# Reordering of the TensorE products inside the narrow edge loop: node sums, attribute sums, adjacency counts and their accumulation flags

A Trainium2 kernel in raw Bass, reviewed for correctness before it was run.

## The reference

~~~python
import numpy as np
import jax
import jax.numpy as jnp
def _softmax(x, axis=-1):
    return jax.nn.softmax(x, axis=axis)
def _gelu(x):
    return jax.nn.gelu(x, approximate=True)
def _silu(x):
    return jax.nn.silu(x)
def _sigmoid(x):
    return jax.nn.sigmoid(x)
def _layernorm(x, axis=-1, eps=1e-05):
    m = jnp.mean(x, axis=axis, keepdims=True)
    v = jnp.var(x, axis=axis, keepdims=True)
    return (x - m) / jnp.sqrt(v + eps)
def _scatter_add(tgt, idx, src, axis=0):
    return tgt.at[idx].add(src)
def _segment_sum(src, seg, n):
    return jax.ops.segment_sum(src, seg, n)
kernel_name = 'mk_gnn_resnorm_d2_gnn_r32_e9491b'
def setup_inputs(seed: int=0):
    np.random.seed(seed)
    _w = jnp.asarray
    def _rec_inputs():
        import jax
        import jax.numpy as jnp
        _gk = jax.random.key(seed)
        x = -0.000202 + 1 * jax.random.normal(jax.random.fold_in(_gk, 1), (3125, 128), jnp.float32)
        _s = jax.random.randint(jax.random.fold_in(_gk, 2), (25000,), 0, 3125, jnp.int32)
        _d = jax.random.randint(jax.random.fold_in(_gk, 3), (25000,), 0, 3125, jnp.int32)
        _loop = jnp.arange(3125, dtype=jnp.int32)
        src = jnp.concatenate([_s, _d, _loop])
        dst = jnp.concatenate([_d, _s, _loop])
        _o = jnp.argsort(dst, stable=True)
        src = src[_o]
        dst = dst[_o]
        edge_attr_128 = -8.513e-05 + 0.999844 * jax.random.normal(jax.random.fold_in(_gk, 12), (53125, 128), jnp.float32)
        edge_type_32 = jax.random.randint(jax.random.fold_in(_gk, 13), (53125,), 0, 32, jnp.int32)
        edge_weight1 = jax.random.uniform(jax.random.fold_in(_gk, 14), (53125, 1), jnp.float32, 0.0, 0.999998)
        return (x, src, dst, edge_attr_128, edge_type_32, edge_weight1)
    x, src, dst, edge_attr_128, edge_type_32, edge_weight1 = _rec_inputs()
    def _L0_gnn_setup():
        import jax, jax.numpy as jnp
        import numpy as np
        N_NODES = 50000
        N_EDGES = 15625
        IN_FEAT = 128
        OUT_FEAT = 128
        NUM_RELS = 32
        NUM_BASES = 8
        key = jax.random.key(seed)
        ks = jax.random.split(key, 8)
        h = jax.random.normal(ks[0], (N_NODES, IN_FEAT), dtype=jnp.float32)
        src = jax.random.randint(ks[1], (N_EDGES,), 0, N_NODES, dtype=jnp.int32)
        dst = jax.random.randint(ks[2], (N_EDGES,), 0, N_NODES, dtype=jnp.int32)
        etype = jax.random.randint(ks[3], (N_EDGES,), 0, NUM_RELS, dtype=jnp.int32)
        norm = jax.random.uniform(ks[4], (N_EDGES, 1), dtype=jnp.float32)
        weight = jax.random.normal(ks[5], (NUM_BASES, IN_FEAT, OUT_FEAT), dtype=jnp.float32) * 0.05
        w_comp = jax.random.normal(ks[6], (NUM_RELS, NUM_BASES), dtype=jnp.float32) * 0.3
        bias_param = jax.random.normal(ks[7], (OUT_FEAT,), dtype=jnp.float32) * 0.05
        return {'h': h, 'src': src, 'dst': dst, 'etype': etype, 'norm': norm, 'weight': weight, 'w_comp': w_comp, 'bias_param': bias_param}
    _L0_gnn_all = _L0_gnn_setup()
    _L0_gnn_in = {k: v for k, v in _L0_gnn_all.items() if k in ('weight', 'w_comp', 'bias_param')}
    del _L0_gnn_all
    def _L1_gnn_setup():
        import jax, jax.numpy as jnp
        import numpy as np
        N_NODES = 50000
        N_EDGES = 20000
        EMB = 128
        BN_EPS = 1e-05
        key = jax.random.key(seed)
        ks = jax.random.split(key, 8)
        node_feat = jax.random.normal(ks[0], (N_NODES, EMB), dtype=jnp.float32)
        edge_feat = jax.random.normal(ks[1], (N_EDGES, EMB), dtype=jnp.float32)
        src = jax.random.randint(ks[2], (N_EDGES,), 0, N_NODES, dtype=jnp.int64)
        dst = jax.random.randint(ks[3], (N_EDGES,), 0, N_NODES, dtype=jnp.int64)
        eps = jnp.zeros((1,), dtype=jnp.float32)
        W1 = jax.random.normal(ks[4], (EMB, 2 * EMB), dtype=jnp.float32) * (1.0 / np.sqrt(EMB))
        b1 = jnp.zeros((2 * EMB,), dtype=jnp.float32)
        gamma = jnp.ones((2 * EMB,), dtype=jnp.float32)
        beta = jnp.zeros((2 * EMB,), dtype=jnp.float32)
        W2 = jax.random.normal(ks[5], (2 * EMB, EMB), dtype=jnp.float32) * (1.0 / np.sqrt(2 * EMB))
        b2 = jnp.zeros((EMB,), dtype=jnp.float32)
        return {'node_feat': node_feat, 'edge_feat': edge_feat, 'src': src, 'dst': dst, 'eps': eps, 'W1': W1, 'b1': b1, 'gamma': gamma, 'beta': beta, 'W2': W2, 'b2': b2}
    _L1_gnn_all = _L1_gnn_setup()
    _L1_gnn_in = {k: v for k, v in _L1_gnn_all.items() if k in ('eps', 'W1', 'b1', 'gamma', 'beta', 'W2', 'b2')}
    del _L1_gnn_all
    return {'x': x, 'src': src, 'dst': dst, 'edge_attr_128': edge_attr_128, 'edge_type_32': edge_type_32, 'edge_weight1': edge_weight1, 'L0_gnn_weight': _L0_gnn_in['weight'], 'L0_gnn_w_comp': _L0_gnn_in['w_comp'], 'L0_gnn_bias_param': _L0_gnn_in['bias_param'], 'L1_gnn_eps': _L1_gnn_in['eps'], 'L1_gnn_W1': _L1_gnn_in['W1'], 'L1_gnn_b1': _L1_gnn_in['b1'], 'L1_gnn_gamma': _L1_gnn_in['gamma'], 'L1_gnn_beta': _L1_gnn_in['beta'], 'L1_gnn_W2': _L1_gnn_in['W2'], 'L1_gnn_b2': _L1_gnn_in['b2']}
def reference(x, src, dst, edge_attr_128, edge_type_32, edge_weight1, L0_gnn_weight, L0_gnn_w_comp, L0_gnn_bias_param, L1_gnn_eps, L1_gnn_W1, L1_gnn_b1, L1_gnn_gamma, L1_gnn_beta, L1_gnn_W2, L1_gnn_b2):
    import jax
    import jax.numpy as jnp
    def _L0_gnn_ref(h, src, dst, etype, norm, weight, w_comp, bias_param):
        import jax, jax.numpy as jnp
        import numpy as np
        N_NODES = 50000
        N_EDGES = 15625
        IN_FEAT = 128
        OUT_FEAT = 128
        NUM_RELS = 32
        NUM_BASES = 8
        hsrc = h[src]
        coef = w_comp[etype]
        msg = jnp.zeros((hsrc.shape[0], weight.shape[2]), dtype=h.dtype)
        for b in range(weight.shape[0]):
            msg = msg + hsrc @ weight[b] * coef[:, b][:, None]
        msg = msg * norm
        node_repr = jax.ops.segment_sum(msg, dst, num_segments=h.shape[0])
        node_repr = node_repr + bias_param
        return jax.nn.relu(node_repr)
    def _L1_gnn_ref(node_feat, edge_feat, src, dst, eps, W1, b1, gamma, beta, W2, b2):
        import jax, jax.numpy as jnp
        import numpy as np
        N_NODES = 50000
        N_EDGES = 20000
        EMB = 128
        BN_EPS = 1e-05
        msg = node_feat[src] + edge_feat
        neigh = jax.ops.segment_sum(msg, dst, num_segments=node_feat.shape[0])
        rst = (1.0 + eps[0]) * node_feat + neigh
        h = rst @ W1 + b1
        mean = jnp.mean(h, axis=0)
        var = jnp.var(h, axis=0)
        h = (h - mean) * jax.lax.rsqrt(var + BN_EPS) * gamma + beta
        h = jax.nn.relu(h)
        out = h @ W2 + b2
        return out
    x = _layernorm(x + _L0_gnn_ref(x, src, dst, edge_type_32, edge_weight1, L0_gnn_weight, L0_gnn_w_comp, L0_gnn_bias_param), axis=-1)
    x = _layernorm(x + _L1_gnn_ref(x, edge_attr_128, src, dst, L1_gnn_eps, L1_gnn_W1, L1_gnn_b1, L1_gnn_gamma, L1_gnn_beta, L1_gnn_W2, L1_gnn_b2), axis=-1)
    return x
_drawn_inputs = setup_inputs
def setup_inputs(seed=0):
    import zlib
    import numpy as np
    out = dict(_drawn_inputs(seed))
    spreads = {'L1_gnn_b1': (0.0, 0.1),
     'L1_gnn_gamma': (1.0, 0.2),
     'L1_gnn_beta': (0.0, 0.1),
     'L1_gnn_b2': (0.0, 0.1)}
    factors = {}
    for name, (base, spread) in spreads.items():
        noise = np.random.default_rng([zlib.crc32(name.encode()), seed]).standard_normal(out[name].shape)
        drawn = base * np.exp(spread * noise) if base else spread * noise
        out[name] = jnp.asarray(drawn.astype(out[name].dtype))
    for name, factor in factors.items():
        out[name] = (out[name] * factor).astype(out[name].dtype)
    return out
~~~

## The kernel before

This version passed the check below.

Parts that the change does not touch are left out, as marked.

~~~python
from contextlib import ExitStack
import concourse.bass as bass
from concourse import mybir
F32 = mybir.dt.float32
F16 = mybir.dt.float16
BF16 = mybir.dt.bfloat16
I32 = mybir.dt.int32
ALU = mybir.AluOpType
ACT = mybir.ActivationFunctionType
AX_X = mybir.AxisListType.X
AX_XY = mybir.AxisListType.XY
ENGINE = mybir.EngineType
P = 128
WIN = 20
FRONT = 12
SHIFT = 5
BACK = WIN - SHIFT
GROUP = 8
UNIT = 2
RING = 4
PAIR = 2
KEYRING = 6
SLOTS = 4
SPREAD = 144
SPAN = 132
FILLED = 96
BLOCK = 2
CHUNK = 512
LN_EPS = 1e-5
BN_EPS = 1e-5
def gnn_resnorm_kernel(nc, x, src, dst, edge_attr, etype, norm, weight, w_comp, bias0,
                       eps, w1, b1, gamma, beta, w2, b2, out):
    N, F = x.shape
    E = src.shape[0]
    B = weight.shape[0]
    R = w_comp.shape[0]
    H = w1.shape[1]
    assert F == P and H == 2 * P and R == 32
    T = -(-E // P)
    U = T // UNIT
    GU = GROUP // UNIT
    COUPLES = U // 2
    FRESH = E - (T - 1) * P
    TQ = T // 4
    assert T == 4 * TQ and T % (GROUP * RING) == 0 and 0 < FRESH <= P
    GROUPS = T // GROUP
    NP = N + WIN - 1
    WIDE = 125
    WIDES = -(-N // WIDE)
    assert WIDES * WIDE <= NP and 4 * WIDE <= 512
    CHUNKS = N // CHUNK
    REST = N - CHUNKS * CHUNK
    CT = CHUNK // P
    assert CHUNKS % 2 == 0 and 0 < REST <= P
    QUADS = TQ // 4
    STEPS = QUADS // 2
    EVEN = N // 16 * 16
    MOST = TQ // 16 * 16
    assert TQ == 8 * STEPS and 0 < MOST < TQ - 1 and EVEN < N and 32 * B <= 512
    HIGHS = -(-N // P)
    KEYS = HIGHS * WIN
    FAR = 4096.0
    PAIRS = GROUPS // PAIR
    BLOCKS = PAIRS // BLOCK
    PITCH = HIGHS * BACK + 1
    assert SHIFT <= FRONT <= BACK and PITCH % 2 == 0
    assert PAIR * GROUP * P <= 2048 and KEYS <= 512 and FAR > KEYS and BLOCKS % 2 == 1
    PU = PAIR * GU
    RU = RING * GU
# ... lines 70 to 72 left out
    PART_TILES = (4, 4, 4, 4, 2, 2, 2)
    LOOPED = len(PART_TILES)
    PART_AT = tuple(sum(PART_TILES[:k]) for k in range(LOOPED + 1))
    LATE_AT = PART_AT[LOOPED] * P
    PARTS = tuple((PART_AT[k] * P, PART_TILES[k] * P) for k in range(LOOPED))
    PARTS += ((LATE_AT, CHUNKS * CHUNK - LATE_AT), (CHUNKS * CHUNK, REST))
    LATE = (LOOPED, LOOPED + 1)
    assert max(PART_TILES) == CT and all(n % 2 == 0 for n in PART_TILES) and 0 < N - LATE_AT <= 512
    PART_OF = [(k, h - first // P) for h in range(HIGHS) for k, (first, n) in enumerate(PARTS)
               if first <= h * P < first + n]
    TWINS = 3
    def done_unit(k):
        return -(-(PART_AT[k + 1] * P * E) // (N * UNIT * P)) + 2
    def counted(u):
        return max(0, min(U, 5 * (u + 1) // 4))
    def store_step(p):
        couple = min(w for w in range(COUPLES + 1) if counted(2 * w - 1) >= (p + 1) * PU)
        return couple // 2
    FIRST = [-(-(done_unit(k) + 2) // 2) * 2 for k in range(LOOPED)]
    AGG_AT = [FIRST[k] + PART_TILES[k] for k in range(LOOPED)]
    BACK_AT, ROOT_AT, TURN_AT, KEEP_AT = 1, 3, 8, 9
    RESIDUAL, NORM, SPLIT, OWN = 0, 2, 3, 5
    LONG = [k for k in range(LOOPED) if PART_TILES[k] == CT]
    SHORT = [k for k in range(LOOPED) if PART_TILES[k] < CT]
    DONE_CHECKS = []
# ... lines 98 to 106 left out
    ALL_COUNTED = min(w for w in range(COUPLES) if counted(2 * w) == U)
    NEARS, FARS, COEFS = 2, 2, 5
    RUN_TILES = CT * SPREAD
    FREE_COEF = -(-RUN_TILES // (GROUP * B))
    LEAD = 3
    FILL_COUNT = 6
# ... lines 113 to 155 left out
    RUNS, REACHED = plan_runs()
    NRUNS = len(RUNS)
    RUN_AT = {run[0]: n for n, run in enumerate(RUNS)}
    LAST_RUNS = [(b, PART_AT[REACHED[b]]) for b in range(BLOCKS)]
    FILLED_BLOCKS = sorted(sorted(range(BLOCKS), key=lambda b: (LAST_RUNS[b][1], b))[:FILL_COUNT])
# ... lines 161 to 169 left out
    TAIL = spaced(FILLED_BLOCKS, [])
    LOAD_ORDER = TAIL + [b for b in range(BLOCKS) if b not in TAIL]
    TAIL = spaced(LOAD_ORDER, TAIL)
    FINALS = [(b, LAST_RUNS[b][1], PART_AT[LOOPED]) for b in TAIL[:FILL_COUNT]]
    FINALS += [(b, PART_AT[LOOPED] if b in FILLED_BLOCKS else LAST_RUNS[b][1], HIGHS) for b in TAIL[FILL_COUNT:]]
    assert all(first < last for _, first, last in FINALS) and len(FINALS) == FILL_COUNT + BLOCKS
    FINAL_BANKS = (7, 3, 4, 6, 5, 1)
    HALF_CHUNK = CHUNK // 2
    PIECES = ((0, HALF_CHUNK), (HALF_CHUNK, HALF_CHUNK))
    PIECES += tuple((k * CHUNK, CHUNK) for k in range(1, CHUNKS)) + ((CHUNKS * CHUNK, REST),)
    OUT_BANKS = (4, 5, 6, 7, 2, 3, 0, 1)
# ... lines 181 to 190 left out
    adjacency = nc.dram_tensor("adjacency", (P, PAIRS, HIGHS * SPREAD), F16, kind="Internal").ap()
    x1_table = nc.dram_tensor("x1_table", (N, F), F32, kind="Internal").ap()
    with ExitStack() as ctx:
        def sb(name, shape, dt=F32):
            return ctx.enter_context(nc.sbuf_tensor(name, shape, dt))
        def sem(name):
            return ctx.enter_context(nc.semaphore(name))
        attrs = sb("attrs", [P, 2 * GROUP, F])
        weighted_flat = sb("weighted", [P, 2 * GROUP * B * WIN])
        WIDTHS, STARTS = (FRONT, BACK), (0, SHIFT)
        HALF = GROUP // 2
        def weighted_tiles(s, i):
            lo = s * HALF * B * sum(WIDTHS) + i * HALF * B * WIDTHS[0]
            return weighted_flat[:, lo:lo + HALF * B * WIDTHS[i]].rearrange("p (t b n) -> p t b n", b=B, n=WIDTHS[i])
# ... lines 205 to 224 left out
        TWIN_AT = 20 * P + 2 * T + 32 * TQ
# ... lines 226 to 238 left out
        STEP_AT = T * B - 2 * P
# ... lines 240 to 269 left out
        LOW_AT = KEYRING * UNIT * PITCH // 2
# ... lines 271 to 273 left out
        LOW = RING * GROUP * F
        W_AT = LOW + T
        OUT_AT = W_AT + B * F
# ... lines 277 to 282 left out
        hot_flat = sb("hot", [P, 2 * GROUP * WIN])
        def hot_tiles(s, i):
            lo = s * HALF * sum(WIDTHS) + i * HALF * WIDTHS[0]
            return hot_flat[:, lo:lo + HALF * WIDTHS[i]].rearrange("p (t n) -> p t n", n=WIDTHS[i])
# ... lines 287 to 311 left out
        LAST_TILES = HIGHS - CHUNKS * CT + 2 * CT
        RUN_WIDTH, LAST_WIDTH = 2 * CT * SPREAD // 2, LAST_TILES * SPREAD // 2
# ... lines 314 to 349 left out
        psum = ctx.enter_context(nc.psum_tensor("psum", [P, 8, 512], F32))
        def unit_psum(u):
            return psum[:, u // 2 % 3, u % 2 * (B + 1) * WIN:(u % 2 + 1) * (B + 1) * WIN].rearrange("p (b n) -> p b n", n=WIN)
        def wide_psum(b):
            return psum[:, b // 4, (b % 4) * WIDE:(b % 4 + 1) * WIDE]
        def adj_psum(u):
            return psum[:, 3 + u % 3, 0:KEYS]
        def adj_counts(u):
            return adj_psum(u).rearrange("p (h n) -> p h n", n=WIN)
        def pair_counts(p):
# ... lines 360 to 498 left out
        def _(sp):
            for s in range(2):
                sp.sem_inc(x1_out[s], 16)
            def load_rows(rows, ap, signal, spare=None):
# ... lines 503 to 510 left out
                else:
                    sp.dma_start(rows[TQ - 1:TQ, 3, P - FRESH:P],
                                 ap[E - FRESH:E].rearrange("(t e) -> t e", t=1)).then_inc(signal, 16)
                    sp.dma_start(rows[TQ - 1:TQ, 3, 0:P - FRESH].unsqueeze(2), spare).then_inc(signal, 16)
            load_rows(src_rows, src, src_in)
            load_rows(dst_rows, dst, rows_in, dst[E - FRESH:E - FRESH + 1].partition_broadcast(P - FRESH).unsqueeze(0))
# ... lines 517 to 526 left out
            with sp.If(wide < 1):
                def load_attrs(g):
                    if g >= 2:
                        sp.wait_ge(sums_mm, (g - 1) * GU // 2)
                    lo = g % 2 * GROUP
                    own = GROUP - 1 if g + 1 == GROUPS else GROUP
                    sp.dma_start(attrs[:, lo:lo + own, :],
                                 attr_tiles[:, g * GROUP:g * GROUP + own, :]).then_inc(attrs_in[g % 2], 16)
                    if own < GROUP:
                        sp.dma_start(attrs[:, lo + own, :], edge_attr[last_edges, :]).then_inc(attrs_in[g % 2], 16)
                def store_adjacency(p):
                    sp.wait_ge(counts_copied, (p + 1) * PU)
                    sp.dma_start(adjacency[:, p:p + 1, :].rearrange("p g n -> p (g n)"),
                                 adj_ring[:, p % 2, :]).then_inc(adj_out[p % 2], 16)
                def load_late_rows_of_x():
                    sp.wait_ge(sums_mm, COUPLES - GU // 2)
                    first, n = PARTS[LOOPED]
                    sp.dma_start(chunk_row(1, LOOPED).rearrange("p (t f) -> p t f", f=F),
# ... lines 545 to 566 left out
                def load_last(b):
# ... lines 568 to 578 left out
                    elif place == 12:
                        sp.wait_ge(counts_mm, U)
                    else:
                        sp.wait_ge(sums_mm, COUPLES)
                    sp.dma_start(last_buffer(b), counts_of(b, LAST_RUNS[b][1], HIGHS)).then_inc(last_in[place], 16)
                load_attrs(0)
                load_attrs(1)
# ... lines 586 to 600 left out
            with sp.Else():
                def load_attr(t, rows):
                    wait_alone(sp, wide_tile[0], t + 1)
                    sp.dma_start(attrs[:, 0, :], rows).then_inc(wide_attr, 16)
                with sp.Fori(0, T - 1) as t:
                    load_attr(t, edge_attr[bass.ds(t * P, P), :])
# ... lines 607 to 640 left out
        def _(pool):
# ... lines 642 to 646 left out
            IMPRECISE = dict(allow_small_or_imprecise_dtypes=True)
# ... lines 648 to 659 left out
            def gather_unit(u):
                if u >= RU + 4:
                    pool.wait_ge(added, u - RU - 2)
                for t in range(u * UNIT, (u + 1) * UNIT):
                    if u >= RU:
                        pool.wait_ge(tiles_read, t - RU * UNIT + 1)
                    pool.indirect_dma_start(
                        gathered[:, t % (RING * GROUP), :], None, x[:, :],
                        bass.IndirectOffsetOnAxis(src_i[:, t:t + 1], 0)).then_inc(gather_in[u % RU], 16)
            pool.wait_ge(src_i_ready, 1)
            for u in range(RU):
                if u >= RU // 2:
                    pool.wait_ge(coef_mm, QUADS * (u + 1 - RU // 2) // (RU // 2))
                gather_unit(u)
            wide = read_flag(pool, ENGINE.Pool)
# ... lines 675 to 677 left out
            with pool.Else():
                for s in range(RU):
                    pool.wait_ge(gather_in[s], 16 * UNIT)
                for r, table in enumerate((x, x1_table)):
                    if r == 1:
# ... lines 683 to 690 left out
        def _(act):
# ... lines 692 to 695 left out
            nc.scalar.activation(quad_rows.rearrange("p (t r) -> p t r", r=32),
                                 ident[0:TQ, 0:TQ].unsqueeze(2).to_broadcast([TQ, TQ, 32]), ACT.Copy).then_inc(quads_ready, 1)
            act.wait_ge(const_ready, 13)
            cut, total = 4 * NP, (B + 1) * NP + SPREAD
# ... lines 700 to 725 left out
            def copy_counts(u):
                p, j = u // PU, u % PU
                if u % GU == 0:
                    offsets = nc.values_load_multi_w_load_instructions(
                        base_row[0:1, u // GU, 1, :], engines=(ENGINE.Activation,), min_val=0, max_val=SPREAD - WIN,
                        skip_runtime_bounds_check_because="the flag says so")[1]
                    places[:] = offsets
                counts, target = adj_counts(u), pair_counts(p)
                if j == 0:
                    act.wait_ge(adj_zeroed, p + 1)
                else:
                    act.wait_ge(counts_copied, u)
                act.wait_ge(counts_mm, u + 1)
                window = target[:, :, bass.ds(places[u % GU], WIN)] if j else target[:, :, 0:WIN]
                nc.scalar.activation(window, counts, ACT.Copy).then_inc(counts_copied, 1)
            def keep_agg(k):
                act.wait_ge(bases_mm, k + 1)
# ... lines 743 to 756 left out
            def keep_x1_columns(k):
                first, n = PARTS[k]
                act.wait_ge(x1_back, k + 1)
                nc.scalar.activation(x1_t[:, first:first + n], psum[:, chunk_bank(k), 0:n],
                                     ACT.Copy).then_inc(x1_kept, 1)
            places = [None] * GU
            with act.If(wide < 1):
                act.wait_ge(coef_ready, STEPS)
# ... lines 765 to 767 left out
                for u in range(U):
                    for c in range(counted(u - 1), counted(u)):
                        copy_counts(c)
                        if c % PU == PU - 1 and c // PU + 1 < PAIRS:
                            zero_tail(c // PU + 1)
                    for k in range(LOOPED):
                        if u == AGG_AT[k]:
# ... lines 775 to 787 left out
            def wide_slots(r):
                for s in range(RU):
                    act.wait_ge(gather_in[s], 16 * UNIT)
                with act.Fori(0, T) as t:
                    act.wait_ge(wide_tile[r], t + 1)
# ... lines 793 to 841 left out
            for p in range(1, len(PIECES)):
                out_deviations(p)
                if p + 3 < len(PIECES):
                    relu_hidden(p + 3)
        @block.tensor
        def _(pe):
            pe.sem_inc(x1_turned, 2)
            pe.sem_inc(agg_turned, 2)
            def turn(rows, bank):
                turned_rows = psum[:, bank, 0:T].rearrange("p (t q) -> p q t", q=4)
                for q in range(4):
                    last = nc.tensor.transpose(turned_rows[:, q, :], rows[:, q, :], ident[0:TQ, 0:TQ])
                return last
            pe.wait_ge(const_ready, 2)
            pe.wait_ge(srcf_ready, 1)
            turn(srcf_rows, 0).then_inc(src_turned, 1)
            def spread_quad(k):
                if k >= 2:
                    pe.wait_ge(quad_built, k - 1)
                nc.tensor.matmul(psum[:, 5 + k % 2, 0:4 * P],
                                 quad_rows[:, k * P:(k + 1) * P],
                                 etype16_rows[:, :, :], start=True, stop=True).then_inc(quad_spread, 1)
            pe.wait_ge(cols_ready, 1)
            for place, col in ((0, base_col), (U, high_col)):
                unit_rows = psum[0:1, 4, place:place + U].rearrange("p (t h) -> p h t", h=2)
                for h in range(2):
                    last = nc.tensor.matmul(unit_rows[:, h, :], col[:, h:h + 1],
                                            ident[0:TQ, 0:TQ], start=True, stop=True)
            last.then_inc(cols_turned, 1)
            pe.wait_ge(rows_ready, 1)
            turn(rel_rows, 1)
            turn(dstf_rows, 2)
            turn(key_rows, 3)
            pe.wait_ge(etype16_ready, 1)
            pe.wait_ge(quads_ready, 1)
            for k in range(2):
                spread_quad(k)
            pe.wait_ge(beyond_ready, 1)
            nc.tensor.matmul(psum[0:1, 4, 2 * U + 9:2 * U + 10], ones_col[0:TQ - 1, :], beyond[0:TQ - 1, 9:10],
                             start=True, stop=True)
            nc.tensor.matmul(psum[0:1, 4, 2 * U:2 * U + 9], ones_col[:, :], beyond[:, 0:9],
                             start=True, stop=True).then_inc(turned, 1)
            def coefficient_products(k):
                c = k // 2
                pe.wait_ge(quad_built, k + 1)
                if k % 2 == 0:
                    if c >= 2:
                        pe.wait_ge(coef_ready, c - 1)
                    else:
                        pe.wait_ge(norm_ready, 1)
                tiles = psum[:, 7 - c % 2 * 7, k % 2 * 16 * B:(k % 2 + 1) * 16 * B].rearrange("p (j q b) -> p q j b", q=4, b=B)
                for q in range(4):
                    for part in range(3):
                        last = nc.tensor.matmul(tiles[:, q, :, :], quad_hot[:, k % 4, q * P:(q + 1) * P],
                                                comp_parts[:, part, :], start=(part == 0), stop=(part == 2))
                last.then_inc(coef_mm, 1)
            pe.wait_ge(norm_in, 16 * 4)
            turn(norm_rows, 0).then_inc(norm_turned, 1)
            def spread_steps():
                pe.wait_ge(steps_ready, 1)
                pe.wait_ge(cols_copied, 1)
                nc.tensor.matmul(psum[:, 3, 0:U - 1], ones_col[0:1, 0:1].to_broadcast([1, P]), step_row,
                                 start=True, stop=True).then_inc(steps_mm, 1)
            pe.wait_ge(comp_split, 1)
            for k in range(QUADS):
                if k == 2:
                    spread_steps()
                if k + 2 < QUADS:
                    spread_quad(k + 2)
                coefficient_products(k)
            wide = read_flag(pe, ENGINE.PE)
            def narrow_sums():
                pe.wait_ge(coef_ready, STEPS)
                pe.wait_ge(rel_copied, 1)
                pe.wait_ge(cols_copied, 2)
                pe.wait_ge(twin_step, 3)
                def sums_of_unit(u):
                    g, s, w = u // GU, u // GU % 2, u // 2
                    pe.wait_ge(gather_in[u % RU], (u // RU + 1) * 16 * UNIT)
                    if u % GU == 0:
                        pe.wait_ge(attrs_in[s], (g // 2 + (2 if g + 1 == GROUPS else 1)) * 16)
                        pe.wait_ge(select_ready, g + 1)
                    if u % 2 == 0:
                        if w >= 3:
                            pe.wait_ge(added, 2 * (w - 2))
                    ps = unit_psum(u)
                    for i in range(UNIT):
                        nc.tensor.matmul(ps[:, 0:B, STARTS[i]:STARTS[i] + WIDTHS[i]],
                                         gathered[:, (u * UNIT + i) % (RING * GROUP), 0:F],
                                         weighted_tiles(s, i)[:, u % GU, :, :], start=(u % 2 == 0 and i == 0),
                                         stop=False, skip_group_check=True).then_inc(tiles_read, 1)
                    for i in range(UNIT):
                        j = (u * UNIT + i) % GROUP
                        last = nc.tensor.matmul(ps[:, B, STARTS[i]:STARTS[i] + WIDTHS[i]], attrs[:, s * GROUP + j, :],
                                                hot_tiles(s, i)[:, u % GU, :],
                                                start=False, stop=(u % 2 == 1 and i == UNIT - 1),
                                                skip_group_check=True)
                    if u % 2:
                        last.then_inc(sums_mm, 1)
                def counts_of_unit(u):
                    pe.wait_ge(keys_ready, u + 1)
                    if u >= 3:
                        pe.wait_ge(counts_copied, u - 2)
                    for i in range(UNIT):
                        last = nc.tensor.matmul(adj_counts(u)[:, :, STARTS[i]:STARTS[i] + WIDTHS[i]],
                                                low_hot[:, u % KEYRING, i, :],
                                                key_hot[:, u % KEYRING, i, 0:HIGHS * WIDTHS[i]]
                                                .rearrange("p (h n) -> p h n", h=HIGHS), start=(i == 0),
                                                stop=(i == UNIT - 1 and u % PU == 0), skip_group_check=True)
                    if u % PU:
                        pe.wait_ge(twins_ready, (u - 1) // GU + 1)
                        last = nc.tensor.matmul(adj_counts(u)[:, :, 0:1], low_hot[:, (u - 1) % KEYRING, UNIT - 1, :],
                                                twin_hot[:, (u - 1) % (TWINS * GU), :].unsqueeze(2),
                                                start=False, stop=True, skip_group_check=True)
                    last.then_inc(counts_mm, 1)
                def bases(k, first, last):
                    lo, n = PARTS[k]
                    if k == LOOPED:
                        n = N - lo
                    for b in range(first, last):
                        product = nc.tensor.matmul(psum[:, chunk_bank(k), 0:n], w_base[:, b, :], sums[:, b, lo:lo + n],
                                                   start=(b == 0), stop=(b == B - 1))
                    if last == B:
                        product.then_inc(bases_mm, 1)
                def turn_back(k):
                    pe.wait_ge(agg_kept, min(k, LOOPED) + 1)
                    for i, rows in tiles_of(PARTS[k][1]):
                        last = nc.tensor.transpose(psum[0:rows, chunk_bank(k), i * P:(i + 1) * P],
                                                   chunk_row(0, k)[:, i * P:i * P + rows], ident[:, :])
                    last.then_inc(agg_back, 1)
                def turn_norm(k):
                    first, n = PARTS[k]
                    pe.wait_ge(st_norm, first // P + len(tiles_of(n)))
                    for i, rows in tiles_of(n):
                        last = nc.tensor.transpose(psum[:, chunk_bank(k), i * P:i * P + rows],
                                                   chunk_row(2, k)[0:rows, i * P:(i + 1) * P], ident[0:rows, 0:rows])
                    last.then_inc(x1_back, 1)
                def block_products(bank, tiles):
                    for h, counts in tiles:
                        k, i = PART_OF[h]
                        for c in range(3):
                            product = nc.tensor.matmul(psum[:, bank, 0:BLOCK * SPAN],
                                                       x1_part(k, c)[:, i * F:(i + 1) * F],
                                                       counts[:, :, 0:SPAN], start=(h == tiles[0][0] and c == 0),
                                                       stop=(h == tiles[-1][0] and c == 2))
                    product.then_inc(nbr_mm, 1)
                def tiles_in(buffer, at, first, last):
                    counts = buffer.rearrange("p g (h n) -> p g h n", n=SPREAD)
                    return [(h, counts[:, :, h - at, :]) for h in range(first, last)]
                def run_products(n):
                    w, b, first, last, place, step = RUNS[n]
                    pe.wait_ge(run_in[place], 16 * (len(run_uses(n)) + 1))
                    pe.wait_ge(parts_ready, last)
                    before = [m for m in range(n) if run_bank(m) == run_bank(n)]
                    if before:
                        pe.wait_ge(nbr_added, BLOCK * (before[-1] + 1))
                    if run_bank(n) == 6:
                        pe.wait_ge(x1_kept, sum(start <= 2 * w for start in FIRST))
                    elif run_bank(n) < 6:
                        pe.wait_ge(counts_copied, U)
                    first, last = PART_AT[first], PART_AT[last]
                    block_products(run_bank(n), tiles_in(run_buffer(n), first, first, last))
                pe.wait_ge(weights_in, 16 * 12)
                for u in range(U):
                    sums_of_unit(u)
                    for c in range(counted(u - 1), counted(u)):
                        counts_of_unit(c)
                    for k in range(LOOPED):
                        step = u - FIRST[k]
                        if step == 0:
                            pe.wait_ge(added, done_unit(k))
                            if k:
                                pe.wait_ge(x1_kept, k)
                            own_bank = [m for m in range(runs_before(u // 2)) if run_bank(m) == 6]
                            if own_bank:
                                pe.wait_ge(nbr_added, BLOCK * (own_bank[-1] + 1))
                        each = B // PART_TILES[k]
                        if 0 <= step < PART_TILES[k]:
                            bases(k, each * step, each * step + each)
                        if u == AGG_AT[k] + BACK_AT:
                            turn_back(k)
                        if u == AGG_AT[k] + TURN_AT:
                            turn_norm(k)
                    if u % 2 and u // 2 in RUN_AT:
                        run_products(RUN_AT[u // 2])
                def final_products(n):
                    b, first, last = FINALS[n]
                    bank = FINAL_BANKS[n % len(FINAL_BANKS)]
                    pe.wait_ge(last_in[LOAD_ORDER.index(b)], 16)
                    tiles = tiles_in(last_buffer(b), LAST_RUNS[b][1], first, last)
                    pe.wait_ge(parts_ready, LOOPED + 2 if last == HIGHS else LOOPED)
                    if n >= len(FINAL_BANKS):
                        pe.wait_ge(nbr_added, final_added(n - len(FINAL_BANKS)))
                    else:
                        earlier = [m for m in range(NRUNS) if run_bank(m) == bank]
                        if earlier:
                            pe.wait_ge(nbr_added, BLOCK * (earlier[-1] + 1))
                        if bank == 6:
                            pe.wait_ge(x1_kept, LOOPED)
                        if bank < 6:
                            pe.wait_ge(counts_copied, U)
                    block_products(bank, tiles)
                pe.wait_ge(added, U)
                bases(LOOPED, 0, B)
                for k in LATE:
                    turn_back(k)
                for n in range(FILL_COUNT):
                    final_products(n)
                for k in LATE:
                    turn_norm(k)
                for n in range(FILL_COUNT, len(FINALS)):
                    final_products(n)
            def wide_round(r):
                with pe.Fori(0, T) as t:
# ... lines 1056 to 1058 left out
                    with pe.Fori(0, WIDES) as w:
                        if r == 0:
                            pe.wait_ge(wide_select, t * WIDES + w + 1)
                            for h in range(B // 4):
                                nc.tensor.matmul(psum[:, h, 0:4 * WIDE], gathered[:, 0, 0:F],
                                                 wide_weighted[:, 4 * h:4 * h + 4, :], start=True, stop=True)
                            last = nc.tensor.matmul(wide_psum(B), attrs[:, 0, :], wide_hot_sb[:, :],
                                                    start=True, stop=True)
                        else:
                            pe.wait_ge(wide_hot[r], t * WIDES + w + 1)
                            last = nc.tensor.matmul(wide_psum(B), gathered[:, 0, 0:F], wide_hot_sb[:, :],
                                                    start=True, stop=True)
                        last.then_inc(wide_mm[r], 1)
            def turn_chunk(bank, source, n):
                for i, rows in tiles_of(n):
                    last = nc.tensor.transpose(psum[0:rows, bank, i * P:(i + 1) * P],
                                               source[:, i * P:i * P + rows], ident[:, :])
                return last
            def through_bases(k, s, n):
                pe.wait_ge(agg_relu, k + 1)
                for b in range(B):
                    last = nc.tensor.matmul(psum[:, s, 0:n], w_base[:, b, :], sums[:, b, span(k, n)],
                                            start=(b == 0), stop=(b == B - 1))
                last.then_inc(agg_mm, 1)
# ... lines 1083 to 1086 left out
            def turn_x1(k, s, n):
                pe.wait_ge(x1_ready, (k + 2) * CT + len(tiles_of(n)))
                pe.wait_ge(x1_t_ready, k + 1)
                for i, rows in tiles_of(n):
                    last = nc.tensor.transpose(psum[:, 4 + s, i * P:i * P + rows], node_stage[0:rows, s, i, :],
                                               ident[0:rows, 0:rows])
                last.then_inc(x1_turned, 1)
# ... lines 1094 to 1102 left out
            def into_hidden(k, s, n):
                pe.wait_ge(hidden_ready, k * 2 + 2)
                for j in range(2):
                    last = nc.tensor.matmul(psum[:, 2 * s + j, 0:n], w1_sb[:, j * P:(j + 1) * P],
                                            sums[:, B, span(k, n)], start=True, stop=True)
                last.then_inc(hidden_mm, 1)
            pe.wait_ge(round_done[1], 1)
            chunk_pipeline(pe, into_hidden)
            def x1_into_out(p):
# ... lines 1112 to 1114 left out
                for i, rows in tiles_of(n):
                    at = first + i * P
                    nc.tensor.matmul(psum[0:rows, OUT_BANKS[p], i * P:(i + 1) * P], x1_t[:, at:at + rows],
                                     centre, start=(i == 0), stop=False)
            def into_out(p):
                first, n = PIECES[p]
                for j in range(2):
                    pe.wait_ge(relu_ready, 2 * p + j + 1)
                    for i, rows in tiles_of(n):
                        at = first + i * P
                        product = nc.tensor.matmul(psum[0:rows, OUT_BANKS[p], i * P:(i + 1) * P],
                                                   hidden[:, j, at:at + rows], w2_sb[:, j, :],
                                                   start=False, stop=(j == 1 and (i + 1) * P >= n))
                product.then_inc(out_mm, 1)
            pe.wait_ge(x1_biased, 1)
            pe.wait_ge(centred, 2)
# ... lines 1131 to 1138 left out
        def _(dve):
# ... lines 1140 to 1166 left out
            for i in range(UNIT):
                last = nc.vector.tensor_scalar(start_col[:, i::UNIT], base_col[:, :], float(STARTS[i]), None, ALU.add)
            link(last)
            nc.vector.tensor_scalar(high_rows, src_rows, P.bit_length() - 1, None, ALU.logical_shift_right)
            link(nc.vector.tensor_tensor(rel_rows, dstf_rows, start_col[:, :].unsqueeze(2).to_broadcast([TQ, 4, P]),
                                         ALU.subtract))
            for i in range(UNIT):
                last = nc.vector.scalar_tensor_tensor(key_rows[:, i::UNIT, :], high_rows[:, i::UNIT, :],
                                                      float(WIDTHS[i]), rel_rows[:, i::UNIT, :], ALU.mult, ALU.add)
            last.then_inc(rows_ready, 1)
            dve.wait_ge(etype_rows_in, 16 * 4)
# ... lines 1178 to 1187 left out
            for i in range(UNIT):
                nc.vector.tensor_scalar(beyond[:, 2 * i:2 * i + 2], reach_col[:, 0, i::UNIT], float(WIDTHS[i]), None,
                                        ALU.is_ge)
            nc.vector.scalar_tensor_tensor(beyond[:, 8:10], reach_col[:, 0, 0::UNIT], float(-SHIFT), reach_col[:, 0, 1::UNIT],
# ... lines 1192 to 1300 left out
            def keys_hot(u):
                if u >= KEYRING:
                    dve.wait_ge(counts_mm, u - KEYRING + 2)
                if u % GU == 0:
                    n = min(GU, U - 1 - u)
                    lo = u % (TWINS * GU)
                    nc.vector.tensor_tensor(twin_hot[:, lo:lo + n, :],
                                            iota_key[:, 1:HIGHS + 1].unsqueeze(1).to_broadcast([P, n, HIGHS]),
                                            twin_key[:, u:u + n].unsqueeze(2).to_broadcast([P, n, HIGHS]),
                                            ALU.is_equal).then_inc(twins_ready, 1)
                for i in range(UNIT):
                    t = u * UNIT + i
# ... lines 1313 to 1315 left out
                    last = nc.vector.tensor_scalar(key_hot[:, u % KEYRING, i, 0:n], iota_key[:, 0:n],
                                                   key_t[:, t:t + 1], None, ALU.is_equal)
                last.then_inc(keys_ready, 1)
            def chunk_residual(k):
                at, n = PARTS[k][0] // P, PARTS[k][1]
# ... lines 1321 to 1385 left out
            def narrow_sums():
# ... lines 1387 to 1393 left out
                for w in range(COUPLES):
# ... lines 1395 to 1397 left out
                    if w - 1 in RUN_AT:
                        firsts = block_bases(RUNS[RUN_AT[w - 1]][1])
                    dve.wait_ge(sums_mm, w + 1)
                    if runs_before(w - 1) > runs_before(w - 2):
                        dve.wait_ge(nbr_added, BLOCK * runs_before(w - 1))
# ... lines 1403 to 1405 left out
                    for j in range(2):
                        u = 2 * w + j
                        window = sums[:, :, bass.ds(places[u % GU], WIN)]
                        if u:
                            dve.wait_ge(added, u)
                        nc.vector.tensor_tensor(window, unit_psum(u), window, ALU.add).then_inc(added, 1)
                    run = RUN_AT.get(w - 1)
                    added_of_run = 0
                    for c in range(min(U, counted(2 * w - 2) + KEYRING), min(U, counted(2 * w) + KEYRING)):
                        keys_hot(c)
                        if run is not None and added_of_run < BLOCK:
                            dve.wait_ge(added, 2 * w + 2)
                            add_run(run, added_of_run, firsts)
                            added_of_run += 1
                    if run is not None:
                        dve.wait_ge(added, 2 * w + 2)
                        for j in range(added_of_run, BLOCK):
                            add_run(run, j, firsts)
                    for k in range(LOOPED):
# ... lines 1425 to 1432 left out
                        if w == couple + OWN:
                            dve.wait_ge(added, 2 * w + 2)
                            dve.wait_ge(nbr_added, BLOCK * runs_before(w))
                            chunk_own(k)
# ... lines 1437 to 1440 left out
                    if w % 2 == 1 and g + 2 < GROUPS:
                        places_hot(g + 2, g)
                        weight_hot(g + 2, g)
                dve.wait_ge(added, U)
                if COUPLES - 1 in RUN_AT:
                    firsts = block_bases(RUNS[-1][1])
# ... lines 1447 to 1589 left out
_INS = ['x', 'src', 'dst', 'edge_attr_128', 'edge_type_32', 'edge_weight1', 'L0_gnn_weight', 'L0_gnn_w_comp',
        'L0_gnn_bias_param', 'L1_gnn_eps', 'L1_gnn_W1', 'L1_gnn_b1', 'L1_gnn_gamma', 'L1_gnn_beta', 'L1_gnn_W2',
        'L1_gnn_b2']
def kernel(**inputs):
# ... lines 1594 to 1599 left out
    for name in _INS:
# ... lines 1601 to 1604 left out
        args.append(nc.dram_tensor(f"in_{name}_dram", a.shape, _mybir.dt.from_np(a.dtype), kind="ExternalInput").ap())
    args.append(nc.dram_tensor("out_0_dram", inputs['x'].shape, _mybir.dt.float32, kind="ExternalOutput").ap())
# ... lines 1607 to 1610 left out
~~~

## The change

The step loop on the TensorE is rearranged so that products which do not need the gathered node rows are issued before the wait on the gather DMA. Each step now opens with the first attribute product, the twin product and the first half of a count unit, and only then waits for `gather_in`. The gathered products, the second attribute product and the rest of the counts follow. The accumulation start flags move to whichever product is now first in each PSUM bank, so the sums stay the same while gather latency is hidden.

~~~diff
--- before.py
+++ after.py
@@ -914,47 +914,63 @@
                 pe.wait_ge(coef_ready, STEPS)
                 pe.wait_ge(rel_copied, 1)
                 pe.wait_ge(cols_copied, 2)
                 pe.wait_ge(twin_step, 3)
-                def sums_of_unit(u):
+                def attribute_product(u, i):
+                    s, j = u // GU % 2, (u * UNIT + i) % GROUP
+                    product = nc.tensor.matmul(unit_psum(u)[:, B, STARTS[i]:STARTS[i] + WIDTHS[i]], attrs[:, s * GROUP + j, :],
+                                             hot_tiles(s, i)[:, u % GU, :],
+                                             start=(u % 2 == 0 and i == 0),
+                                             stop=(u % 2 == 1 and i == UNIT - 1), skip_group_check=True)
+                    if u % 2 and i == UNIT - 1:
+                        product.then_inc(sums_mm, 1)
+                def gathered_product(u, i):
+                    nc.tensor.matmul(unit_psum(u)[:, 0:B, STARTS[i]:STARTS[i] + WIDTHS[i]],
+                                     gathered[:, (u * UNIT + i) % (RING * GROUP), 0:F],
+                                     weighted_tiles(u // GU % 2, i)[:, u % GU, :, :], start=False,
+                                     stop=False, skip_group_check=True).then_inc(tiles_read, 1)
+                def wait_for_unit(u):
                     g, s, w = u // GU, u // GU % 2, u // 2
-                    pe.wait_ge(gather_in[u % RU], (u // RU + 1) * 16 * UNIT)
                     if u % GU == 0:
                         pe.wait_ge(attrs_in[s], (g // 2 + (2 if g + 1 == GROUPS else 1)) * 16)
                         pe.wait_ge(select_ready, g + 1)
-                    if u % 2 == 0:
-                        if w >= 3:
-                            pe.wait_ge(added, 2 * (w - 2))
-                    ps = unit_psum(u)
+                    if u % 2 == 0 and w >= 3:
+                        pe.wait_ge(added, 2 * (w - 2))
+                def twin_product(c):
+                    pe.wait_ge(keys_ready, c + 1)
+                    if c >= 3:
+                        pe.wait_ge(counts_copied, c - 2)
+                    if c % PU:
+                        pe.wait_ge(twins_ready, (c - 1) // GU + 1)
+                        nc.tensor.matmul(adj_counts(c)[:, :, 0:1], low_hot[:, (c - 1) % KEYRING, UNIT - 1, :],
+                                         twin_hot[:, (c - 1) % (TWINS * GU), :].unsqueeze(2),
+                                         start=True, stop=False, skip_group_check=True)
+                def count_product(c, i):
+                    product = nc.tensor.matmul(adj_counts(c)[:, :, STARTS[i]:STARTS[i] + WIDTHS[i]],
+                                               low_hot[:, c % KEYRING, i, :],
+                                               key_hot[:, c % KEYRING, i, 0:HIGHS * WIDTHS[i]]
+                                               .rearrange("p (h n) -> p h n", h=HIGHS),
+                                               start=(i == 0 and c % PU == 0), stop=(i == UNIT - 1),
+                                               skip_group_check=True)
+                    if i == UNIT - 1:
+                        product.then_inc(counts_mm, 1)
+                def products_of_step(u):
+                    counts = list(range(counted(u - 1), counted(u)))
+                    wait_for_unit(u)
+                    attribute_product(u, 0)
+                    if counts:
+                        twin_product(counts[0])
+                        count_product(counts[0], 0)
+                    pe.wait_ge(gather_in[u % RU], (u // RU + 1) * 16 * UNIT)
                     for i in range(UNIT):
-                        nc.tensor.matmul(ps[:, 0:B, STARTS[i]:STARTS[i] + WIDTHS[i]],
-                                         gathered[:, (u * UNIT + i) % (RING * GROUP), 0:F],
-                                         weighted_tiles(s, i)[:, u % GU, :, :], start=(u % 2 == 0 and i == 0),
-                                         stop=False, skip_group_check=True).then_inc(tiles_read, 1)
-                    for i in range(UNIT):
-                        j = (u * UNIT + i) % GROUP
-                        last = nc.tensor.matmul(ps[:, B, STARTS[i]:STARTS[i] + WIDTHS[i]], attrs[:, s * GROUP + j, :],
-                                                hot_tiles(s, i)[:, u % GU, :],
-                                                start=False, stop=(u % 2 == 1 and i == UNIT - 1),
-                                                skip_group_check=True)
-                    if u % 2:
-                        last.then_inc(sums_mm, 1)
-                def counts_of_unit(u):
-                    pe.wait_ge(keys_ready, u + 1)
-                    if u >= 3:
-                        pe.wait_ge(counts_copied, u - 2)
-                    for i in range(UNIT):
-                        last = nc.tensor.matmul(adj_counts(u)[:, :, STARTS[i]:STARTS[i] + WIDTHS[i]],
-                                                low_hot[:, u % KEYRING, i, :],
-                                                key_hot[:, u % KEYRING, i, 0:HIGHS * WIDTHS[i]]
-                                                .rearrange("p (h n) -> p h n", h=HIGHS), start=(i == 0),
-                                                stop=(i == UNIT - 1 and u % PU == 0), skip_group_check=True)
-                    if u % PU:
-                        pe.wait_ge(twins_ready, (u - 1) // GU + 1)
-                        last = nc.tensor.matmul(adj_counts(u)[:, :, 0:1], low_hot[:, (u - 1) % KEYRING, UNIT - 1, :],
-                                                twin_hot[:, (u - 1) % (TWINS * GU), :].unsqueeze(2),
-                                                start=False, stop=True, skip_group_check=True)
-                    last.then_inc(counts_mm, 1)
+                        gathered_product(u, i)
+                    attribute_product(u, 1)
+                    if counts:
+                        count_product(counts[0], 1)
+                    for c in counts[1:]:
+                        twin_product(c)
+                        for i in range(UNIT):
+                            count_product(c, i)
                 def bases(k, first, last):
                     lo, n = PARTS[k]
                     if k == LOOPED:
                         n = N - lo
@@ -1002,11 +1018,9 @@
                     first, last = PART_AT[first], PART_AT[last]
                     block_products(run_bank(n), tiles_in(run_buffer(n), first, first, last))
                 pe.wait_ge(weights_in, 16 * 12)
                 for u in range(U):
-                    sums_of_unit(u)
-                    for c in range(counted(u - 1), counted(u)):
-                        counts_of_unit(c)
+                    products_of_step(u)
                     for k in range(LOOPED):
                         step = u - FIRST[k]
                         if step == 0:
                             pe.wait_ge(added, done_unit(k))
~~~

## The check

The check is the build for the chip, then a run in the instruction-level simulator with its race detector on. The run must end, and the outputs must be finite and agree with the reference within bounds. The ways it can end:

A. it passes
B. a data race: two accesses to the same memory (SBUF, PSUM or DRAM) that nothing orders, a PSUM bank conflict among them
C. a semaphore race: a wait that different increments can meet, or an increment or clear that is not ordered with a wait and can change what the wait sees
D. deadlock or hang: instructions wait on each other for ever, whether the build finds the cycle, the simulator stops, or the run times out
E. NaN or inf turns up in an output or on the way
F. wrong values: finite, but they differ from the reference by more than the check allows
G. a read of memory that was never written or still holds another tile's data, or an access out of bounds
H. the build refuses the kernel: no space, an operand or instruction that the hardware rules do not allow, or a check of the builder such as low-precision accumulation
I. the chip stops the program with an error

## The review, before the run

**PSUM flags, sums (banks 0–2).** A bank holds an even and an odd unit, 2 × 9 × 20 = 360 columns.
- The opener is now `attribute_product(u, 0)` with `start=(u % 2 == 0 and i == 0)`. Every gathered product has `start=False`.
- A start clears the written-bits of the whole bank on all quadrants written (the Trainium skill, "PSUM — Partial Sum Buffer"). `attrs` gives 128 output columns, so all four quadrants are cleared.
- The i=0 products then overwrite columns 0–11. The i=1 products add on 5–11 and overwrite 12–19. All 20 columns of each of the 9 rows are written.
- The odd unit finds its bits still clear. The old code relied on the same rule for the attribute row, so it is already proven here.

**PSUM flags, counts (banks 3–5).**
- When `c % PU` is nonzero, the twin product opens with `start=True` on column 0 of each of the 25 groups, and the i=0 count has `start=False`. It adds on column 0 and overwrites 1–11.
- When `c % PU == 0` there is no twin and `start=(i == 0 and c % PU == 0)` opens the bank.
- Exactly one start occurs per unit. Counts are small integers, so their order does not matter.
- Interleaved sums and counts use different banks, so neither start clears the other's bits.

**Bank reuse.**
- `added >= 2 * (w - 2)` still precedes the first write of couple w, and covers both units of couple w-3.
- `counts_copied >= c - 2` is inside `twin_product`, ahead of any write to bank 3 + c%3. It runs even when no twin is emitted.

**What each increment certifies.**
- `sums_mm` sits on `attribute_product(odd u, 1)`, the last sums product of the couple. Slot reuse of `attrs`, `hot` and `weighted` therefore stays covered.
- `counts_mm` sits on the i=1 count, after the twin has read `low_hot[c-1]`. The wait `counts_mm >= u - KEYRING + 2` in `keys_hot` still protects the key ring.
- The first count of step u finishes after all sums of u, so `counts_mm` still implies what it implied before. `sums_mm` implies slightly more.
- `tiles_read` is still two per unit, in tile order. `counts_mm` is still one per unit.

**Deadlock, the place of least trust.** Only odd u = 2w+1 matters, because only there does `sums_mm` advance.
- Keys: c = counted(2w) needs `keys_ready >= counted(2w)+1`. DVE iteration w-1 yields counted(2w-2)+6, and counted grows by at most 3 over two steps, so 6 ≥ 3+1.
- Start: the loop's key range at w=0 begins at 6. Keys 0–5 must come before the first `sums_mm` wait, because the old code needed key 0 before unit 1.
- DVE in iteration w waits for `counts_mm >= counted(2w)+1`. This is the first count of step 2w+1, which PE completes without DVE's iteration w.
- `counts_copied >= c-2` needs ACT steps up to 2w-1. Their chunk work depends on earlier PE steps and DVE iterations.
- Adjacency ring: ACT waits for the SP store of pair p-1, placed at couple ceil(3.2p). If SP first does `load_attrs(g+2)`, it needs `sums_mm` at most ceil(3.2p)+2. PE at the blocking step has already given at least ceil(3.2p)+3. The SP loop is not shown, so a little risk stays.
- Pool gathers run RU = 16 units ahead and need only older `tiles_read` and `added`.

**Operands.** `attrs_in` and `select_ready` precede the attribute product. `gather_in` precedes both gathered products. `twins_ready` precedes the twin read. `hot_tiles` and `twin_hot` indices are unchanged.

**Edges.** counted(-1) = 0 and counted(0) = 1, so step 0 has one count. Counts end at u = 166 of 208, and `if counts` handles the rest. No call to the removed helpers remains in the code shown.

**Group checks.** Every reordered matmul keeps `skip_group_check=True`. The old code also put the stop on products that write only part of the columns, and later unskipped products in those banks passed.

Chances: A 89%, B 2%, C 1%, D 4%, E 0.5%, F 2%, G 0.5%, H 1%, I 0%.
Forecast: A

## The result

The version passed the check. It also gave the right result on a Trainium2 chip.

## Why

**Accumulation flags of the sums.** The product issued first in a couple is now `attribute_product(u, 0)` with `start=(u % 2 == 0 and i == 0)`, and `gathered_product` has `start=False, stop=False`. The start clears the bits of the whole bank, so each later product overwrites columns not yet written and adds on written ones. Per row, the first product covers columns 0–11 and the second 5–19, so only 5–11 are added. The odd unit lies in other columns of the same bank, whose bits are still clear.

Had the start stayed on the first gathered product, two things would go wrong. The first attribute product would add onto data of an older couple, and the later clear would make the second attribute product overwrite columns 5–11. That would be case F; this slip was not run.

**Accumulation flags of the counts.** The twin product moved from last to first. It takes `start=True`, and the count product takes `start=(i == 0 and c % PU == 0)`. Exactly one of the two conditions holds for each unit, so each unit opens its bank once. Keeping the old `start=(i == 0)` would have cleared the twin's bits and overwritten column 0, losing those edges (not run).

**Numbers.** Within each column the additions of the sums keep their old order. Only the twin is added in a new place, and counts are small integers, exact in any order.

**What each increment covers.** `sums_mm` is on the second attribute product of the odd unit, the last sums product of its couple. `counts_mm` is on the second count product, after the twin in TensorE order. For unit c the twin reads `low_hot[:, (c - 1) % KEYRING, ...]`. The DVE rewrites that slot at key unit c+5, behind `dve.wait_ge(counts_mm, u - KEYRING + 2)`, which is then c+1: unit c is complete. An increment left on the twin would have let ScalarE's `act.wait_ge(counts_mm, u + 1)` pass while the count products could still be writing the bank (not run).

**Bank reuse.** `pe.wait_ge(added, 2 * (w - 2))` precedes the opening attribute product. `pe.wait_ge(counts_copied, c - 2)` stands at the head of `twin_product`, outside `if c % PU`, so it also guards the units without a twin. Inside that `if` it would have left every eighth unit unguarded (not run).

**Progress.** The new dependence is that the first count of step u is waited for before the gathered products of step u. In code order the TensorE at step 2w+1 waits for `keys_ready` of unit counted(2w). DVE iteration w−1 has already built keys up to counted(2w−2)+6, and two steps add at most three counts, so at most counted(2w−2)+4 keys are needed. The DVE does not have to enter iteration w, where it waits for `sums_mm >= w + 1`. With a `KEYRING` of 3 or less this count would fail (not run).

The same first count needs `counted(2w) - 2` units copied. ScalarE reaches that by its step 2w−1, since one step adds at most two counts.

**Operands.** `wait_for_unit` takes `attrs_in` and `select_ready` before the attribute product. `gather_in` is still waited for before both gathered products.

**Not settled.** The result does not say which branch of the `wide` flag ran; the changed code is in the narrow one. Parts of the SP, DVE and ScalarE loops are left out, so the progress argument is complete only for the printed waits. Nothing shows whether the new order is faster.

## On a chip

The kernel gave the right result on the chip, so nothing stays open for that run's values, though its speed is not shown. In general the written-bits deserve a check of their own: the Trainium skill, "PSUM — Partial Sum Buffer", says that they persist across kernels on a core and that a wrongly opened group gives wrong sums with no error, so a group must not rest on bits left from before; in the code here each bank's first product carries the start.

## The review in hindsight

The review was right. The step that decided it was listing, for each bank, the one product that is now issued first and checking that it alone carries the start: "Exactly one start occurs per unit" for the counts, and the attribute product for the sums. That closed the way to wrong values through the flags.

The second decisive step was putting numbers on the new wait order: "6 ≥ 3+1" for the keys, and the finding that the first count of step 2w+1 needs nothing from DVE iteration w. It kept 4% for a hang because the SP loop is left out, which was fair.

One small gap: it did not say that the changed code runs only when the `wide` flag selects the narrow branch.

## What to carry to other kernels

When matmuls of accumulation groups that are open at once in the same PSUM bank and quadrants are reordered, find the product that is now first in each such bank, and check that it alone carries the start, that it writes every 32-partition quadrant the others write, and that every column is either freshly overwritten or meant to be added. Then check that each semaphore increment sits on the last product whose reads or writes it stands for. When a wait moves ahead of work that another engine needs, count with the real ring depth how far that engine has already run ahead.
